# Macaron transformer block: gated FFN, causal rotary attention, gated FFN

A Trainium2 kernel in raw Bass, and a series of changes to it. Each change is traced through the code, then its result is given.

The kernel runs a gated feed-forward phase, causal attention over 16 groups of four heads, and a second feed-forward phase on 4 × 1024 rows of width 256. `timetable` declares every piece of work with a place, a model duration and an `after` list, and `settle` simulates the five engines to fix each engine's order and the PSUM bank of each PE piece. Each engine program then walks its own list and emits hand-written semaphore waits, whose values come from `done` by piece name. PE pieces that claim a bank also call `take`, which waits for the pieces that emptied their bank. SBUF tensors are placed by hand, several of them over the same bytes at different times, and internal DRAM tensors carry data that is rearranged or read back later.

## The inputs

The reference program's inputs, by name, type and shape:

~~~text
L0_attn_x: float32 [4, 1024, 256]
L0_attn_Wq: float32 [256, 256]
L0_attn_Wk: float32 [256, 256]
L0_attn_Wv: float32 [256, 256]
L0_attn_Wo: float32 [256, 256]
L0_ffn_gate_w: float32 [704, 256]
L0_ffn_up_w: float32 [704, 256]
L0_ffn_down_w: float32 [256, 704]
L0_ffn_gate_s: float32 [704]
L0_ffn_up_s: float32 [704]
L0_ffn_down_s: float32 [256]
~~~

## The kernel

This version passes the check below. Parts that the changes do not touch are left out, as marked.

~~~python
from contextlib import ExitStack
import numpy as np
import concourse.bass as bass
from concourse import mybir
from concourse.alu_op_type import AluOpType as ALU
F32 = mybir.dt.float32
F32R = mybir.dt.float32r
BF16 = mybir.dt.bfloat16
I32 = mybir.dt.int32
U16 = mybir.dt.uint16
ACT = mybir.ActivationFunctionType
AX = mybir.AxisListType.X
XY = mybir.AxisListType.XY
P = 128
B, T, D = 4, 1024, 256
H, HD = 16, 16
INTER = 704
NT = B * T // P
BT = T // P
NI = 6
GUW = 2 * INTER
NG = 4
GROUPS = B * NG
EPS = 1e-5
BIG = 1e30
GU_COLS = [(0, 384), (384, 768), (768, 1152), (1152, GUW)]
DN_ROWS = [(0, 3), (3, NI)]
VW = 17 * H
QK, PTN, HSLOTS = 3, 3, 8
TURN_POOL = ()
Q_PARTS, K_PARTS = (0, 0, 1), (0, 1, 0)
def gu_part(col):
    return next(i for i, (a, z) in enumerate(GU_COLS) if a <= col < z)
def ld(gr, cc):
    return (f"dma_ld{gr % QK}{cc}", gr, cc)
def turn_of(kind, gr, c2):
    return (f"dma_{kind}{c2}", gr, c2)
def hl_by(ph, c, i):
    return ("pool_hl" if i < NI - 1 else "dve_hl", ph, c, i)
def raises(piece):
    kind, a = piece[0], piece[1:]
    if kind == "act_id":
        return [(kind, 16)]
    if kind in INNER:
        some = INNER[kind]
        if kind == "pool_r" and a[0] not in TURN_POOL:
            some = ()
        if kind == "dve_nm" and a[1] == 0:
            some = some[1:]
        return [(s, 1) for s in some] + [(kind, 1)]
    if kind[:4] == "dma_":
        n = 16
        if kind[:6] in DMAS:
            n *= DMAS[kind[:6]]
        return [(kind, n)]
    return [(kind, 1)]
EMPTIES = {"act_exp": "act_out", "act_o": "act_out", "act_v": "act_out", "act_nt": "act_out", "act_xh": "act_out", "act_qk": "act_out",
           "act_silu": "act_out", "dve_max": "dve_out", "dve_rope": "dve_out", "dve_xl": "dve_out", "dve_h": "dve_out", "dve_t2": "dve_out",
           "dve_xo": "dve_out"}
INNER = {"dve_va": ("dve_bn", "dve_ag"), "dve_nm": ("dve_mn", "dve_nh"), "pool_r": ("pool_ts", "pool_tc"), "dve_flagint": ("dve_flagsum",)}
DMAS = {"dma_ld": 4, "dma_zw": 3, "dma_nm": 2, "dma_oc": 2, "dma_on": 2, "dma_sp": 2, "dma_w2": 2}
def s_units(gr):
    out = []
    for c2 in range(2):
        for t in range(4 * c2, 4 * c2 + 4):
            for ch in range(c2 + 1):
                for u in ("a",) if ch == c2 and t % 4 < 2 else (0, 1):
                    out.append((gr, t, ch, u))
    return out
def s_width(t, ch):
    return 512 if ch < t // 4 else (t % 4 + 1) * P
def units_of(c2, j):
    return ("a",) if j - 4 * c2 > 1 else (0, 1)
def e_units(gr, c2):
    return [(gr, c2, j, u) for j in range(4 * c2 + 4) for u in units_of(c2, j)]
def e_skip(c2, j):
    return max(j - 4 * c2, 0) * P
LAG = {"PE": 200, "ACT": 190, "DVE": 150, "POOL": 120, "SP": 1900}
ENGINES = {"pe": "PE", "act": "ACT", "dve": "DVE", "pool": "POOL", "dma": "SP"}
def act_ns(n):
    return 50 + n / 1.2
def dve_ns(n):
    return 65 + n / 0.96
def pool_ns(n):
    return 90 + n * 2.37
class Timetable:
    def __init__(self):
        self.place, self.ns, self.after, self.room, self.empties, self.mode, self.bytes = {}, {}, {}, {}, {}, {}, {}
        self.slot, self.prior, self.rings = {}, {}, {}
        self.order = {e: [] for e in ("PE", "ACT", "DVE", "POOL", "SP")}
        self.bank, self.emptied, self.began = {}, {}, {}
    def add(self, place, ns, *piece, after=(), room=None, empties=(), mode="full", size=0):
        assert piece not in self.place, piece
        self.place[piece], self.ns[piece], self.after[piece] = place, ns, [x for x in after if x]
        self.room[piece], self.empties[piece], self.mode[piece], self.bytes[piece] = room, empties, mode, size
    def ring(self, name, size, item):
        had = self.rings.setdefault(name, [])
        self.slot[name, item] = len(had) % size
        self.prior[name, item] = had[-size] if len(had) >= size else None
        had.append(item)
    def settle(self):
# ... lines 102 to 110 left out
        def offer(piece):
            ready[engine[piece]].append((self.place[piece], number[piece], piece))
# ... lines 113 to 127 left out
        def choose(e):
            if e != "PE":
                if not ready[e]:
                    return None
                item = min(ready[e])
                ready[e].remove(item)
                return item[2], ()
            best = None
            held = {kind: sum(h is not None and h[0] == kind for h in holders) for kind in QUOTA}
            first = next((x for x in by_place if x not in self.began), by_place[-1])
            for item in ready[e]:
                if item[0] > self.place[first] + WINDOW or held.get(item[2][0], 0) + 2 > QUOTA.get(item[2][0], 9):
                    continue
                kind = item[2][0]
                cost = item[0] + (0 if self.mode[item[2]] == mode[0] else MODE_PLACE) - URGE.get(kind, (0,) * 9)[held.get(kind, 0)]
                if best is None or (cost, item) < best[:2]:
                    got = rooms(item[2])
                    if got is not None:
                        best = (cost, item, got)
            if best is None:
                return None
            ready[e].remove(best[1])
            return best[1][2], best[2]
        todo = len(self.place)
        while todo or ends:
            over = sorted(x for x in ends if x[0] <= now)
            ends = [x for x in ends if x[0] > now]
            for _, _, piece in over:
                for use in self.empties[piece]:
                    for b in self.bank[use]:
                        holders[b], drain[b] = None, piece
                for x in next_ones.get(piece, ()):
                    left[x] -= 1
                    if not left[x]:
                        offer(x)
            for e in self.order:
                while free[e] <= now:
                    got = choose(e)
                    if got is None:
                        break
                    piece, banks = got
                    ns = self.ns[piece]
                    if e == "PE":
                        if self.room[piece] and self.room[piece][0] == "with":
                            self.bank[piece] = self.bank[self.room[piece][1]]
# ... lines 173 to 179 left out
                                    self.bank[piece + (hh,)] = (b,)
                        if self.mode[piece] != mode[0]:
                            ns += MODE_NS[mode[0], self.mode[piece]]
                            mode[0] = self.mode[piece]
                        ns += WAIT_NS * (len({engine[x] for x in self.emptied.get(piece, ())}) - 1 > 0)
                    free[e] = now + ns
                    end = free[e] + LAG[e]
                    if e == "SP":
                        dma_free = max(dma_free, free[e]) + self.bytes[piece] / DMA_RATE
                        end = dma_free + LAG[e]
                    self.order[e].append(piece)
                    self.began[piece] = now
                    ends.append((end, number[piece], piece))
                    todo -= 1
            later = [free[e] for e in self.order if free[e] > now and ready[e]] + [x[0] for x in ends]
            if not later:
                assert not todo, [(p, [x for x in self.after[p] if x not in self.began]) for p in self.place if p not in self.began][:12]
                break
            now = min(later)
        self.length = now
MODE_PLACE, WAIT_NS, DMA_RATE, WINDOW = 1.0, 80, 200.0, 60.0
MODE_NS = {("full", "half"): 190, ("col", "half"): 110, ("half", "full"): 30, ("half", "col"): 30, ("full", "col"): 60, ("col", "full"): 60}
AHEAD = 4.0
URGE = {"pe_s": (12, 12, 12, 12, 4, 0, 0), "pe_st": (12, 12, 8, 8, 0, 0, 0)}
QUOTA = {"pe_s": 5, "pe_st": 5}
def x_ready(who, c):
    if who == "f1":
        return [("dma_x00",), ("dma_x02",)] if c == 0 else [(f"dma_x{c}",)]
    if who == "a":
        return [("pool_x", 1, c, 0), ("pool_x", 1, c, 1)]
    return [("dve_xo", c // 2, 2 * (c % 2)), ("dve_xo", c // 2, 2 * (c % 2) + 1)]
def x_users(who, c):
    if who == "a":
        return [("pe_qk", c // 2, c % 2, w, ab) for w in range(2) for ab in range(2)] + [("pe_v", c // 2, c % 2, 3)]
    return [("pe_u", int(who[1]), c, NI - 1)]
def pt_slot_of(c2, j):
    if c2 == 0:
        return (0, 1, 2, 1)[j], (0, 0, 0, 384)[j]
    return (3, 4, 5, 6, 7, 8, 9, 8)[j], (0, 0, 0, 0, 0, 0, 0, 384)[j]
PT_USES = 10
def pt_before(gr, c2, j):
    n = PT_USES * gr + pt_slot_of(c2, j)[0] - PTN
    if n < 0:
        return None
    g, s = divmod(n, PT_USES)
    return ("pe_pv", g, 0 if s < 3 else 1, (0, 1, 1, 0, 0, 1, 1, 2, 3, 3)[s])
def timetable():
    p = Timetable()
    add = p.add
    F = 16.4
    f1 = [12 + F * c + (8 if c else 0) for c in range(9)]
    G = 27.5
    at0 = f1[8] + 4
    A = [at0 + G * gr for gr in range(GROUPS + 2)]
    f2 = [A[GROUPS] + 2 + F * c for c in range(9)]
    def loads():
        n = 0
        for name, size in (("x00", 0.26), ("x02", 0.26), ("rg0", 0.4), ("rg1", 0.4), ("rg2", 0.4), ("rg3", 0.26), ("gs", 0), ("us", 0),
                           ("rd0", 0.4), ("rd1", 0.4), ("x1", 0.5), ("ds", 0.13), ("x2", 0.5), ("rq", 0.8), ("ro", 0.26), ("x3", 0.5),
                           ("mk", 0.2), ("cos", 0.5), ("sin", 0.5), ("x4", 0.5), ("x5", 0.5), ("x6", 0.5), ("x7", 0.5)):
            add(-100 + n, 600, "dma_" + name, size=size * 0.6e6)
            n += 1
            if name == "x1":
                for m in range(6):
                    add(-100 + n, 600, f"dma_wc{m}", after=[(f"dma_rg{m}" if m < 4 else f"dma_rd{m - 4}",)], size=0.24e6)
                    n += 1
        add(-101, 100, "act_id")
    def x_pass(who, c, at):
        p.ring(*(("XA", 1) if (who, c // 2) == ("a", 0) else ("X", 2)), (who, c))
        p.ring("ST", 2, (who, c))
        p.ring("XN", 1, (who, c))
        st, xn, x = p.prior["ST", (who, c)], p.prior["XN", (who, c)], p.prior["XA" if (who, c // 2) == ("a", 0) else "X", (who, c)]
        add(at, 1900, "dve_va", who, c, after=x_ready(who, c) + ([("act_xn",) + st] if st else []))
        add(at, 1070, "pool_rs", who, c, after=[("dve_va", who, c)])
        add(at, 110, "dve_nb", who, c, after=[("pool_rs", who, c)])
        add(at + 2, 4 * 491, "act_xn", who, c, after=[("dve_nb", who, c)] + ([("pe_xT",) + xn + (1,)] if xn else []))
        for kt in range(2):
            add(at + 4, 400, "pe_xT", who, c, kt, after=[("act_xn", who, c), ("act_id",)] + (x_users(*x) if x else []), room=(1,))
            add(at + 5, act_ns(512), "act_xh", who, c, kt, after=[("pe_xT", who, c, kt)] + (x_users(*x) if x else []))
            add(at + 5, dve_ns(512), "dve_xl", who, c, kt, after=[("act_xh", who, c, kt)], empties=[("pe_xT", who, c, kt)])
    def x_in(who, c):
        return [(s, who, c, kt) for kt in range(2) for s in ("act_xh", "dve_xl")]
    def weights():
# ... lines 263 to 273 left out
        add(f1[1], 2400, "dma_sp", after=[(f"dma_wc{n}",) for n in range(6)], size=2.2e6)
    def consts():
        add(-100, 200, "pool_const")
        add(-10, 2600, "pool_v1", 0)
    def ffn(ph, c, at):
        who, last = f"f{ph}", []
        def wcopy(col):
            return [(f"dma_wc{gu_part(col)}",)] if ph == 1 else []
        for i in range(NI):
            key = at + 2.25 * i
            w = [("pe_branch",)] if ph == 1 else [("dma_w2",)]
            p.ring("G" + who, 2, (ph, c, i))
            p.ring("h" + who, HSLOTS, (ph, c, i))
            g, h = p.prior["G" + who, (ph, c, i)], p.prior["h" + who, (ph, c, i)]
            room = [("pe_dn", ph, h[1], 1, 1)] if h else [("pe_st", GROUPS - 2, 1, 7, "a")] if ph == 2 else []
            first = [("pe_st", GROUPS - 1, 1, 7, "a")] + [("act_exp", GROUPS - 1, 1, 7, "a", hh) for hh in range(2)] if ph == 2 and c == 0 else []
            room += first + ([("dve_h",) + g] if g else [])
            if i < NI - 1:
                add(key, 925, "pe_g", ph, c, i, after=x_in(who, c) + w + room + wcopy(2 * P * i), room=(1,))
            add(key + 1, 925, "pe_u", ph, c, i, after=x_in(who, c) + w + room + wcopy(2 * P * i + P * (i < NI - 1)), room=(1,))
            gate = ("pe_g" if i < NI - 1 else "pe_u", ph, c, i)
            add(key + 1, 586, "act_silu", ph, c, i, after=[gate] + ([("dve_h",) + g] if g else []) + first,
                empties=[gate] if i < NI - 1 else [])
            add(key + 2, 774, "dve_h", ph, c, i, after=[("act_silu", ph, c, i), ("pe_u", ph, c, i)] + ([hl_by(*g)] if g else []),
                empties=[("pe_u", ph, c, i)])
            add(key + 2, 550, "act_hh", ph, c, i, after=[("dve_h", ph, c, i)] + room)
            add(key + 3, pool_ns(512) if i < NI - 1 else dve_ns(512), *hl_by(ph, c, i), after=[("act_hh", ph, c, i)])
            last += [("act_hh", ph, c, i), hl_by(ph, c, i)]
        w = [("pe_branch",)] if ph == 1 else [("dma_w2",)]
        for pr in range(2):
            key = at + F + 1.5 + 5 * pr
            add(key, 1320, "pe_dn", ph, c, pr, 0, after=last + w + [("dma_wc4",), ("dma_wc5",)], room=(1,))
            add(key + 1, 1320, "pe_dn", ph, c, pr, 1, after=[("pe_dn", ph, c, pr, 0)], room=("with", ("pe_dn", ph, c, pr, 0)))
            p.ring("T2" + who, 2, (ph, c, pr))
            t2 = p.prior["T2" + who, (ph, c, pr)]
            add(key + 2, dve_ns(512) + 100, "dve_t2", ph, c, pr,
                after=[("pe_dn", ph, c, pr, 1), ("dma_ds",)] + ([("pool_x",) + t2] if t2 else [("pe_st", GROUPS - 1, 1, 7, "a")] if ph == 2 else []),
                empties=[("pe_dn", ph, c, pr, 0)])
            add(key + 2, pool_ns(512), "pool_x", ph, c, pr, after=[("dve_t2", ph, c, pr)])
            if ph == 2:
                add(key + 2, 600, "dma_out", c, pr, after=[("pool_x", ph, c, pr)], size=2.6e5)
    ffn1_end = [("pe_u", 1, 7, NI - 1), ("pe_dn", 1, 7, 1, 1), ("pool_x", 1, 7, 0), ("pool_x", 1, 7, 1), ("dma_sp",)]
    split = [("pool_wl", n) for n in ("q", "o")] + [("act_mk",)] + [x for n in range(6) for x in ((f"dma_wc{n}",), ("dve_flag", n))]
    def qkv(b, cc, at, z):
        c = 2 * b + cc
        key = lambda n: at + 6 + (z - at - 6) * n / 7
        x_pass("a", c, at)
        for w in range(2):
            p.ring("T", 1, (b, cc, w))
            was = p.prior["T", (b, cc, w)]
            for ab in range(2):
                add(key(2 * w + ab), 1385, "pe_qk", b, cc, w, ab, after=x_in("a", c) + [("act_wh", "q"), ("pool_wl", "q")] + ([("pool_zl",) + was] if was else split), room=(1,))
            banks_of = [("pe_qk", b, cc, w, ab) for ab in range(2)]
            free = [("act_zh",) + was, ("pool_zl",) + was] if was else split
            if b in TURN_POOL:
                for ab in range(2):
                    add(key(2 * w + ab), act_ns(512), "act_qk", b, cc, w, ab, after=banks_of[ab:ab + 1] + free, empties=banks_of[ab:ab + 1])
                turned = [("act_qk", b, cc, w, ab) for ab in range(2)]
            else:
                add(key(2 * w + 1), 4 * dve_ns(512), "dve_rope", b, cc, w, after=banks_of + free + [("dma_cos",), ("dma_sin",)], empties=banks_of)
                turned = [("dve_rope", b, cc, w)]
            add(key(2 * w + 1.3), (6 if b in TURN_POOL else 2) * pool_ns(512), "pool_r", b, cc, w, after=turned + [("dma_cos",), ("dma_sin",)])
            add(key(2 * w + 2), act_ns(1024), "act_zh", b, cc, w, after=[("pool_r", b, cc, w)] + ([("dma_zw",) + was] if was else []))
            add(key(2 * w + 2), pool_ns(1024), "pool_zl", b, cc, w, after=[("act_zh", b, cc, w)])
            add(key(2 * w + 2), 1800, "dma_zw", b, cc, w, after=[("act_zh", b, cc, w), ("pool_zl", b, cc, w)], size=1.57e6)
        for i in range(4):
            pr = i // 2
            room = (1,) if i % 2 == 0 else ("with", ("pe_v", b, cc, i - 1))
            add(key(4 + 0.5 * i), 715, "pe_v", b, cc, i, after=x_in("a", c) + [("act_wh", "q"), ("pool_wl", "q")] + ([("pe_v", b, cc, i - 1)] if i % 2 else [("pool_v1", b % 2)] + ([("pe_pv", NG * (b - 2) + NG - 1, 1, 3)] if b >= 2 else [])), room=room)
            if i % 2:
                add(key(4 + 0.5 * i), act_ns(512) + 60, "act_v", b, cc, pr, after=[("pe_v", b, cc, i), ("pool_v1", b % 2)]
                    + ([("pe_pv", NG * (b - 2) + NG - 1, 1, 3)] if b >= 2 else []), empties=[("pe_v", b, cc, i - 1)])
    def buffers(k):
        add(A[0] - 5, 1200, f"dma_on{k}", after=split if k == 0 else ffn1_end)
    def bring(gr):
        b = gr // NG
        for cc in range(2):
            room = [("pe_st", gr - QK, 1, 7, "a")] if gr >= QK else split if gr == 0 else ffn1_end
            add(A[gr] - 2 * G + 10 * cc, 2400, *ld(gr, cc), after=[("dma_zw", b, cc, 0), ("dma_zw", b, cc, 1)] + room, size=0.79e6)
# ... lines 353 to 381 left out
    def heads(gr, at, z):
# ... lines 383 to 386 left out
        for unit, n in zip(units, cost):
# ... lines 388 to 399 left out
            if u != 0:
                done_by = [("act_exp", gr, c2, j, u2, hh) for u2 in units_of(c2, j) for hh in range(2)]
                if j >= 4 * c2:
                    add(key + 1, 640, "pool_mask", gr, c2, j, after=done_by)
                    done_by.append(("pool_mask", gr, c2, j))
                if j % 2 == 0:
                    before = done_by
                else:
                    w = sum({0: 790, 128: 600, 256: 420, 384: 250}[e_skip(c2, i)] for i in (j - 1, j))
                    first = j == 1
                    add(key + 2.2, w, "pe_pv", gr, c2, j // 2, after=before + done_by + ([] if first else [("pe_pv", gr, c2, j // 2 - 1)])
                        + [("act_v", b, x, pr) for x in range(c2 + 1) for pr in range(2)],
                        room=(1,) if first else ("with", ("pe_pv", gr, c2, 0)), mode="col")
            if (j, u) == (4 * c2 + 3, "a"):
                n = 2 * gr + c2
# ... lines 415 to 428 left out
    def oproj(b, c2, at, z):
        ready = [(s, b, gp, c2) for gp in range(2) for s in ("act_lh", "pool_ll")] + [("act_wh", "o"), ("pool_wl", "o")]
        for i in range(4):
            t = 4 * c2 + i
            key = at + (z - at) * i / 4
            add(key, 715, "pe_o", b, t, after=ready + ([("pe_o", b, t - 1)] if t % 2 else []), room=("with", ("pe_o", b, t - 1)) if t % 2 else (1,))
            if t % 2:
                add(key + 1, dve_ns(512), "dve_xo", b, t // 2, after=[("pe_o", b, t)], empties=[("pe_o", b, t - 1)])
# ... lines 437 to 460 left out
        else:
            maxima(gr, A[gr - 1], A[gr] - 1)
        heads(gr, A[gr], A[gr + 1])
    for b in range(B):
        oproj(b, 0, A[NG * b + NG] + 1, A[NG * b + NG] + 9)
        oproj(b, 1, A[NG * b + NG] + 9, A[NG * b + NG] + 20)
    add(A[12], 2400, "dma_w2", after=[("dma_zw", 3, 1, 0), ("dma_zw", 3, 1, 1), ("pe_v", 3, 1, 3), ("act_v", 3, 1, 1), ("pe_pv", 11, 1, 3), ("dma_sp",)], size=2.2e6)
    for c in range(8):
        ffn(2, c, f2[c])
    p.settle()
    return p
class Engine:
    def __init__(self, name, sems, done):
        self.name, self.sems, self.done, self.met, self.eng = name, sems, done, {}, None
    def wait_ge(self, sem, *step):
        value = self.done[(sem,) + step]
        sem = EMPTIES.get(sem, sem)
        if self.met.get(sem, 0) < value:
            self.met[sem] = value
            self.eng.wait_ge(self.sems[sem], value)
def macaron(nc, x_in, wgu, wd, wqkv, wo, gsc, usc, dsc, ident_in, cos_in, sin_in, mask_in, out):
    ctx = ExitStack()
    with ctx:
        cursor = [16512]
        def place(name, shape, dt=F32, at=None):
            size = int(np.prod(shape[1:])) * (2 if dt == BF16 else 4)
            off = cursor[0] if at is None else at
# ... lines 488 to 491 left out
            return t
        def lay(at, *items):
            made = []
            for name, shape, dt in items:
                made.append(place(name, shape, dt, at=at))
                at += (int(np.prod(shape[1:])) * (2 if dt == BF16 else 4) + 31) // 32 * 32
            return made, at
        psum = ctx.enter_context(nc.psum_tensor("psum", [P, 8, 512], F32))
        X = place("X", [P, NT, D])
        IDT = place("IDT", [P, P])
        COS = place("COS", [P, T])
        SIN = place("SIN", [P, T])
        DS = place("DS", [P, D])
        GS = place("GS", [P, NI])
        US = place("US", [P, NI])
        EB = place("EB", [P, 2, P], BF16)
        MB = place("MB", [P, P + 64], BF16)
        CST = place("CST", [P, 8])
        NH, ONE, FS = CST[:, 0:4], CST[:, 4:5], CST[0:1, 5:6]
        FL = place("FL", [P, 16])
        FLAG = place("FLAG", [1, 2], I32)
        ST, MV = ([place(f"{n}{i}", [P, 4, s]) for i in range(2)] for n, s in (("ST", 6), ("MV", 2)))
        ROW = place("ROW", [P, 2, 3, 4])
        VE, RS, NB = ([ROW[:, i, n, :] for i in range(2)] for n in range(3))
        NP = [place(f"NP{i}", [P, 2, BT, 4]) for i in range(2)]
        NM = [place(f"NM{i}", [P, 2, 2, 2, 2, 4], F32R) for i in range(2)]
        NMT = [place(f"NMT{i}", [32, P], F32R) for i in range(2)]
        SU, RC = ([place(f"{n}{i}", [P, 16]) for i in range(2)] for n in ("SU", "RC"))
        ONES = place("ONES", [2, 32], F32R)
        WOH = place("WOH", [P, 2, D], F32R)
        WOL = place("WOL", [P, 2, D], F32R)
        XN = place("XN", [P, 4, D])
        XH = [place(f"XH{i}", [P, 2, 512], F32R) for i in range(2)]
        XL = [place(f"XL{i}", [P, 2, 512], F32R) for i in range(2)]
        w2 = cursor[0]
        WQH = place("WQH", [P, 2, 768], F32R)
        WQL = place("WQL", [P, 2, 768], F32R)
        raw = cursor[0]
        TR = place("TR", [P, 4, 512])
        ZH = place("ZH", [P, 2, 512], F32R)
        ZL = place("ZL", [P, 2, 512], F32R)
        V0 = place("V0", [P, BT * VW + 16])
        qk0 = cursor[0]
        Q = [place("Q0", [P, 2, T], F32R)]
        K = [place("K0", [P, 2, T], F32R)]
# ... lines 537 to 543 left out
        (V1,), at = lay(at, ("V1", [P, BT * VW + 16], F32))
        V = [V0, V1]
        OS, at = lay(at, *((f"OS{i}", [P, 512], F32) for i in range(2)))
        oc_at = at
        OC, at = lay(oc_at, *((f"{n}{i}", [P, 512], F32) for i in range(4) for n in ("OC", "SC")))
        OP, _ = lay(oc_at, *((f"{n}{i}", [P, 512], F32R) for i in range(4) for n in ("OL", "OH")))
        WG, WD, G, HF, T2, HH, HL = ({} for _ in range(7))
        big = (("WG", [P, 2, GUW], F32R), ("WD", [P, NI, D], F32R))
        small = tuple((f"{n}{i}", [P, 512], F32) for n in ("G", "HF", "T2") for i in range(2))
        rows = tuple((f"{n}{i}", [P, 512], F32R) for i in range(HSLOTS) for n in ("HH", "HL"))
        for ph, spots in ((1, (zone, None, None)), (2, (w2, qk0, zone))):
            at = None
            got = []
            for spot, items in zip(spots, (big, small, rows)):
                made, at = lay(at if spot is None else spot, *((f"{n}_f{ph}", s, d) for n, s, d in items))
                got.append(made)
            WG[ph], WD[ph] = got[0]
            G[ph], HF[ph], T2[ph] = got[1][0:2], got[1][2:4], got[1][4:6]
            HH[ph], HL[ph] = got[2][0::2], got[2][1::2]
            if ph == 1:
                (xh, xl), _ = lay(at, ("XH2", [P, 2, 512], F32R), ("XL2", [P, 2, 512], F32R))
                XH.append(xh)
                XL.append(xl)
        (RG,), at = lay(raw, ("RG", [P, 2, GUW], F32))
        (RD, RQ, RO, MK), at = lay(qk0, ("RD", [P, NI, D], F32), ("RQ", [P, 2, 768], F32), ("RO", [P, 2, D], F32), ("MK", [P, 448], F32))
        ZD = nc.dram_tensor("zd", (B, 2, 3, 2, 8, H, T), F32, kind="Internal").ap()
        NMD = nc.dram_tensor("nmd", (2, 32, P), F32, kind="Internal").ap()
        OD = nc.dram_tensor("od", (2, P, 512), F32, kind="Internal").ap()
        RD_ = nc.dram_tensor("rd_", (2, 4, 512), F32, kind="Internal").ap()
        WGD = nc.dram_tensor("wgd", (P, 2, GUW), F32, kind="Internal").ap()
        WDD = nc.dram_tensor("wdd", (P, NI, D), F32, kind="Internal").ap()
        def f32(ap):
            return ap.bitcast(F32)
# ... lines 577 to 583 left out
        for name in ("PE", "ACT", "DVE", "POOL", "SP"):
            for piece in plan.order[name]:
                for signal, by in raises(piece):
                    sem = EMPTIES.get(signal, signal)
                    if sem not in sems:
                        sems[sem] = ctx.enter_context(nc.semaphore(sem))
# ... lines 590 to 592 left out
        S = sems | {signal: sems[sem] for signal, sem in EMPTIES.items() if sem in sems}
        def bank(*use):
            return psum[:, plan.bank[use][0], :]
        def pair(*use):
            return bank(*use).rearrange("p (a n) -> p a n", a=2)
        def x_ring(who, c):
            return "XA" if (who, c // 2) == ("a", 0) else "X"
        def x_slot(who, c):
            return 2 if x_ring(who, c) == "XA" else slot["X", (who, c)]
        def tile_of(who, c, i):
            return 4 * c + i
        def wait_weights(e):
            for n in ("q", "o"):
                e.wait_ge("pool_wl", n)
            e.wait_ge("act_mk")
            for n in range(6):
                e.wait_ge("dve_flag", n)
                e.wait_ge(f"dma_wc{n}")
        def wait_ffn1(e):
            e.wait_ge("pe_u", 1, 7, NI - 1)
            e.wait_ge("pe_dn", 1, 7, 1, 1)
            for pr in range(2):
                e.wait_ge("pool_x", 1, 7, pr)
            e.wait_ge("dma_sp")
        def wait_qk_buffer(e, gr):
            if gr >= QK:
                e.wait_ge("pe_st", gr - QK, 1, 7, "a")
            elif gr:
                wait_ffn1(e)
            else:
                wait_weights(e)
        def wait_x_rows(e, who, c):
            was = prior[x_ring(who, c), (who, c)]
            if was:
                for piece in x_users(*was):
                    e.wait_ge(*piece)
        def wait_x_in(e, who, c, kt):
            e.wait_ge("act_xh", who, c, kt)
            e.wait_ge("dve_xl", who, c, kt)
        def wait_gu_weights(e, ph, col):
            if ph == 2:
                e.wait_ge("dma_w2")
            else:
                e.wait_ge(f"dma_wc{gu_part(col)}")
        def h_lanes(i):
            return (slice(0, P), slice(0, P)) if i < NI - 1 else (slice(0, 64), slice(64, P))
        def pt_view(gr, c2, j):
            s, off = pt_slot_of(c2, j)
            w = 512 - e_skip(c2, j)
            return PT[(PT_USES * gr + s) % PTN][:, 4 * off:4 * off + 4 * w].rearrange("p (h n) -> p h n", h=4)
        def shift_parts(gr, c2, part):
            return NM[gr % 2][:, c2, :, part, :, :].rearrange("p a b t -> p t a b")
        def tensor_program(e, todo, general):
            tn = nc.tensor
            def take(piece):
                for was in sorted(emptied.get(piece, ()), key=lambda was: -done[was]):
                    e.wait_ge(*was)
            def three(dst, terms, last):
                for m, (x, w) in enumerate(terms):
                    ins = tn.matmul(dst, x, w, start=(m == 0), stop=(m == len(terms) - 1))
                ins.then_inc(S[last], 1)
            for piece in todo:
                kind, a = piece[0], piece[1:]
                if kind == "pe_xT":
                    who, c, kt = a
                    e.wait_ge("act_id")
                    e.wait_ge("act_xn", who, c)
                    take(piece)
                    for i in range(4):
                        ins = tn.transpose(bank(*piece)[:, i * P:(i + 1) * P], XN[:, i, kt * P:(kt + 1) * P], IDT[:, :])
                    ins.then_inc(S["pe_xT"], 1)
                elif kind in ("pe_g", "pe_u"):
                    ph, c, i = a
                    who = f"f{ph}"
                    k = x_slot(who, c)
                    col = 2 * P * i + (P if kind == "pe_u" and i < NI - 1 else 0)
                    wait_gu_weights(e, ph, col)
                    take(piece)
                    for kt in range(2):
# ... lines 672 to 678 left out
                elif kind == "pe_flag":
                    e.wait_ge("dve_flags")
                    e.wait_ge("pool_const")
                    take(piece)
                    tn.matmul(bank(*piece)[0:1, 0:6], ONE, FL[:, 8:14], start=True, stop=True).then_inc(S["pe_flag"], 1)
                elif kind == "pe_dn":
                    ph, c, pr, tt = a
# ... lines 686 to 699 left out
                    for n, (part, i) in enumerate(terms):
                        h, w = part[:, rows], WD[ph][:, i, :]
                        ins = tn.matmul(dst, f32(h) if general else h, f32(w) if general else w, start=(n == 0), stop=(n == len(terms) - 1))
                    ins.then_inc(S["pe_dn"], 1)
                elif kind == "pe_qk":
                    b, cc, w, ab = a
                    c = 2 * b + cc
                    k, cols = x_slot("a", c), slice((2 * w + ab) * P, (2 * w + ab + 1) * P)
                    e.wait_ge("act_wh", "q")
                    e.wait_ge("pool_wl", "q")
                    take(piece)
                    for kt in range(2):
                        wait_x_in(e, "a", c, kt)
                    three(bank(*piece), [(wp[:, kt, cols], x[k][:, kt, :]) for kt in range(2) for wp, x in ((WQH, XH), (WQH, XL), (WQL, XH))], "pe_qk")
                elif kind == "pe_v":
# ... lines 715 to 717 left out
                    e.wait_ge("act_wh", "q")
                    e.wait_ge("pool_wl", "q")
                    if i % 2 == 0:
                        take(piece)
# ... lines 722 to 725 left out
                elif kind == "pe_s":
# ... lines 727 to 730 left out
                    e.wait_ge(*ld(gr, c2))
                    e.wait_ge("act_mk")
                    take(piece)
                    o, w = n - P, max(n, 256)
# ... lines 735 to 744 left out
                                dst = pair(*piece, hh)[:, :, o + 64 * half:o + P]
                                m = m.unsqueeze(1).broadcast_to([64, 2, P - 64 * half])
                            else:
                                dst = bank(*piece, hh)[:, o + 64 * half:o + P]
                            ins = tn.matmul(dst, EB[r, half, :], m, start=False, stop=(half == 1))
                    ins.then_inc(S["pe_s"], 1)
                elif kind == "pe_nT":
                    gr, c2 = a
                    e.wait_ge("dve_nm", gr, c2)
                    take(piece)
                    src = f32(NM[gr % 2][:, c2, :, :, :, :]).rearrange("p a b c t -> p (a b c t)")
                    tn.transpose(bank(*piece)[0:32, 0:P], src, IDT[:, :]).then_inc(S["pe_nT"], 1)
                elif kind == "pe_st":
                    gr, c2, j, u = a
                    k, skip = gr % QK, e_skip(c2, j)
                    base = min(skip, 256)
                    e.wait_ge(f"dma_on{k}")
                    e.wait_ge(*ld(gr, c2))
                    e.wait_ge(*ld(gr, j // 4))
                    e.wait_ge(*turn_of("nm", gr, c2))
                    take(piece)
                    for p in ((0, 1) if u == "a" else (u,)):
# ... lines 767 to 771 left out
                elif kind == "pe_pv":
# ... lines 773 to 776 left out
                    for j in (2 * jj, 2 * jj + 1):
# ... lines 778 to 780 left out
                        for u in units_of(c2, j):
                            for hh in range(2):
                                e.wait_ge("act_exp", gr, c2, j, u, hh)
                        e.wait_ge("act_v", b, j // 4, j % 4 // 2)
                        for h in (3, 2, 1, 0):
                            col = VW * j + 17 * (4 * g + h)
                            ins = tn.matmul(bank(*piece)[32 * h:32 * h + 32, skip:512], V[b % 2][:, col:col + 32], pt_view(gr, c2, j)[:, h, :],
                                            start=(j == 0), stop=(j == 4 * c2 + 3))
                    ins.then_inc(S["pe_pv"], 1)
                elif kind == "pe_o":
                    b, t = a
                    c2, rows = t // 4, slice(t % 4 * P, (t % 4 + 1) * P)
                    e.wait_ge("act_wh", "o")
                    e.wait_ge("pool_wl", "o")
                    if t % 2 == 0:
                        take(piece)
# ... lines 797 to 803 left out
        def scalar_program(e):
            sc = nc.scalar
            for piece in plan.order["ACT"]:
                kind, a = piece[0], piece[1:]
                if kind == "act_id":
                    sc.dma_start(IDT[:, :], ident_in).then_inc(S["act_id"], 16)
                elif kind == "act_wh":
                    n = a[0]
                    e.wait_ge(f"dma_r{n}")
                    src, dst = (RQ, WQH) if n == "q" else (RO, WOH)
                    sc.activation(dst[:, :, :], src[:, :, :], ACT.Copy).then_inc(S["act_wh"], 1)
                elif kind == "act_mk":
                    e.wait_ge("dma_mk")
                    sc.activation(EB[:, :, :], MK[:, 0:256].rearrange("p (a n) -> p a n", a=2), ACT.Copy)
                    sc.activation(MB[:, :], MK[:, 256:448], ACT.Copy).then_inc(S["act_mk"], 1)
                elif kind == "act_xn":
                    who, c = a
# ... lines 821 to 823 left out
                    if was:
                        e.wait_ge("pe_xT", *was, 1)
                    for i in range(4):
                        ins = sc.activation(XN[:, i, :], X[:, tile_of(who, c, i), :], ACT.Identity,
                                            bias=NB[k][:, i:i + 1], scale=RS[k][:, i:i + 1])
                    ins.then_inc(S["act_xn"], 1)
                elif kind == "act_xh":
                    who, c, kt = a
                    e.wait_ge("pe_xT", *a)
                    wait_x_rows(e, who, c)
                    sc.activation(XH[x_slot(who, c)][:, kt, :], bank("pe_xT", *a), ACT.Copy).then_inc(S["act_xh"], 1)
                elif kind == "act_silu":
                    ph, c, i = a
# ... lines 837 to 843 left out
                    elif ph == 2:
                        e.wait_ge("pe_st", GROUPS - 1, 1, 7, "a")
                    sc.activation(G[ph][slot[f"Gf{ph}", a]][ul, :], bank(*gate)[gl, :], ACT.Silu, scale=GS[gl, i:i + 1]).then_inc(S["act_silu"], 1)
                elif kind == "act_hh":
                    ph, c, i = a
# ... lines 849 to 851 left out
                    if was:
                        e.wait_ge("pe_dn", ph, was[1], 1, 1)
                    elif ph == 2:
                        e.wait_ge("pe_st", GROUPS - 2, 1, 7, "a")
                    sc.activation(HH[ph][slot[f"hf{ph}", a]][ul, :], HF[ph][slot[f"Gf{ph}", a]][ul, :], ACT.Copy).then_inc(S["act_hh"], 1)
                elif kind == "act_zh":
                    b, cc, w = a
                    was = prior["T", a]
                    e.wait_ge("pool_r", *a)
                    if was:
                        e.wait_ge("dma_zw", *was)
                    sc.activation(ZH[:, :, :], TR[:, 0:2, :], ACT.Copy).then_inc(S["act_zh"], 1)
                elif kind == "act_qk":
                    b, cc, w, ab = a
                    was = prior["T", (b, cc, w)]
                    e.wait_ge("pe_qk", *a)
                    e.wait_ge("pool_zl", *was)
                    sc.activation(TR[:, ab, :], bank("pe_qk", *a), ACT.Copy).then_inc(S["act_qk"], 1)
                elif kind == "act_v":
                    b, cc, pr = a
                    j = 4 * cc + 2 * pr
                    e.wait_ge("pe_v", b, cc, 2 * pr + 1)
                    e.wait_ge("pool_v1", b % 2)
                    if b >= 2:
                        e.wait_ge("pe_pv", NG * (b - 2) + NG - 1, 1, 3)
                    dst = V[b % 2][:, 0:BT * VW].rearrange("p (j h n) -> p j h n", j=BT, n=17)[:, j:j + 2, :, 0:HD]
                    sc.activation(dst, bank("pe_v", b, cc, 2 * pr).rearrange("p (j h n) -> p j h n", j=2, n=HD), ACT.Copy).then_inc(S["act_v"], 1)
                elif kind == "act_nt":
                    gr, c2 = a
                    e.wait_ge("pe_nT", *a)
                    if gr:
                        e.wait_ge(*turn_of("nw", gr - 1, c2))
                    sc.activation(NMT[c2][:, :], bank("pe_nT", *a)[0:32, 0:P], ACT.Copy).then_inc(S["act_nt"], 1)
                elif kind == "act_exp":
                    gr, c2, j, u, hh = a
                    skip = e_skip(c2, j)
                    was = pt_before(gr, c2, j)
                    e.wait_ge("pe_st", gr, c2, j, u)
                    if was:
# ... lines 891 to 895 left out
                    else:
                        src, dst = bank("pe_st", *a)[:, skip:512], pt_view(gr, c2, j)[:, 2 * hh + u, :]
                    sc.activation(dst, src, ACT.Exp, scale=0.25).then_inc(S["act_exp"], 1)
                elif kind == "act_o":
                    gr, c2 = a
                    e.wait_ge("pe_pv", gr, c2, 2 * c2 + 1)
                    if gr:
                        e.wait_ge(*turn_of("ow", gr - 1, c2))
                    else:
                        wait_ffn1(e)
                    sc.activation(OS[c2][:, :], bank("pe_pv", gr, c2, 0), ACT.Copy).then_inc(S["act_o"], 1)
                elif kind == "act_lh":
                    b, gp, c2 = a
                    e.wait_ge("pool_on", *a)
                    n = 2 * (2 * gp + c2)
                    sc.activation(OP[n + 1][:, :], OC[n][:, :], ACT.Copy).then_inc(S["act_lh"], 1)
        def vector_program(e):
            ve = nc.vector
            for piece in plan.order["DVE"]:
                kind, a = piece[0], piece[1:]
                if kind == "dve_va":
# ... lines 917 to 919 left out
                    for ready in x_ready(who, c):
                        e.wait_ge(*ready)
                    if was:
                        e.wait_ge("act_xn", *was)
# ... lines 924 to 930 left out
                    e.wait_ge("dve_ag", *a)
                    ve.tensor_scalar(VE[k], MV[k][:, :, 1], EPS, None, ALU.add).then_inc(S["dve_va"], 1)
                elif kind == "dve_nb":
                    who, c = a
# ... lines 935 to 937 left out
                elif kind == "dve_xl":
                    who, c, kt = a
                    e.wait_ge("act_xh", *a)
                    k = x_slot(who, c)
                    ve.tensor_tensor(XL[k][:, kt, :], bank("pe_xT", *a), f32(XH[k][:, kt, :]), ALU.subtract).then_inc(S["dve_xl"], 1)
                elif kind == "dve_flag":
                    n = a[0]
# ... lines 945 to 1258 left out
        def _(eng):
            sp.eng = eng
            sync_program(sp)
        @block.gpsimd
        def _(eng):
            pool.eng = eng
            gpsimd_program(pool)
        @block.scalar
        def _(eng):
            act.eng = eng
            scalar_program(act)
        @block.vector
        def _(eng):
            dve.eng = eng
            vector_program(dve)
# ... lines 1274 to 1288 left out
def rope_tables():
    half = HD // 2
    inv = (np.float32(1.0) / np.power(np.float32(10000.0), np.arange(half, dtype=np.float32) / np.float32(half)))
    fr = np.arange(T, dtype=np.float32)[:, None] * inv.astype(np.float32)[None, :]
    c, s = np.cos(fr).astype(np.float32), np.sin(fr).astype(np.float32)
    return np.repeat(c.T, H, axis=0), np.repeat(s.T, H, axis=0)
def kernel(**inputs):
# ... lines 1296 to 1337 left out
    args = [nc.dram_tensor(n, v.shape, mybir.dt.from_np(v.dtype), kind="ExternalInput").ap() for n, v in arrays.items()]
    out = nc.dram_tensor("out", (B, T, D), F32, kind="ExternalOutput").ap()
# ... lines 1340 to 1343 left out
~~~

## The check

Each version is built for the chip and then run in the instruction-level simulator with its race detector on. The run must end, and the outputs must be finite and agree with the reference within bounds. A version can fail by a data race (a PSUM bank conflict among them), a semaphore race, a deadlock, NaN or inf, wrong values, a read of memory that it has not written, or a refusal by the build. The simulator fills memory that was never written with NaN and refuses most reads of bytes that still belong to an earlier tile.

## Change 1, to the kernel above

~~~diff
--- before.py
+++ after.py
@@ -237,11 +237,11 @@
         for name, size in (("x00", 0.26), ("x02", 0.26), ("rg0", 0.4), ("rg1", 0.4), ("rg2", 0.4), ("rg3", 0.26), ("gs", 0), ("us", 0),
                            ("rd0", 0.4), ("rd1", 0.4), ("x1", 0.5), ("ds", 0.13), ("x2", 0.5), ("rq", 0.8), ("ro", 0.26), ("x3", 0.5),
                            ("mk", 0.2), ("cos", 0.5), ("sin", 0.5), ("x4", 0.5), ("x5", 0.5), ("x6", 0.5), ("x7", 0.5)):
-            add(-100 + n, 600, "dma_" + name, size=size * 0.6e6)
+            add(-100 + n, 600, "dma_" + name, size=size * 1e6)
             n += 1
             if name == "x1":
                 for m in range(6):
-                    add(-100 + n, 600, f"dma_wc{m}", after=[(f"dma_rg{m}" if m < 4 else f"dma_rd{m - 4}",)], size=0.24e6)
+                    add(-100 + n, 600, f"dma_wc{m}", after=[(f"dma_rg{m}" if m < 4 else f"dma_rd{m - 4}",)], size=0.4e6)
                     n += 1
         add(-101, 100, "act_id")
     def x_pass(who, c, at):
~~~

The change raises the estimated byte counts that `loads` gives the load and `dma_wc` pieces, so `settle` may choose other engine orders and PSUM banks. Two things are to be checked: whether the waits written in the engine programs cover every hazard in whatever order `settle` returns, and whether no engine's new order puts a piece ahead of one that its own waits need.

Both edited numbers are `size` arguments. In `settle` they enter the clock through `dma_free = max(dma_free, free[e]) + self.bytes[piece] / DMA_RATE`, so the `rg0` load lasts 2000 ns of model time instead of 1200. No `after` list, SBUF address or written wait changes. The programs fetch thresholds by piece, `value = self.done[(sem,) + step]`, so a piece that moves takes its count with it. `wait_gu_weights` still names the `dma_wc` copy of its own columns, `act_xh` names its `pe_xT` and the last users of its slot, and a PE piece that gets another bank waits in `take` for the pieces in `emptied`. The printed waits are tied to pieces, not to positions.

In the loop of `settle`, `offer(x)` is called when `left[x]` reaches zero, once every `after` entry has ended in the model. Most of the waits have twins there: `pe_g` and `pe_u` list `wcopy(...)`, `act_zh` lists `pool_r` and the prior `dma_zw`, `act_v` lists `pool_v1` and the older `pe_pv`. Waits that point only backwards along one timeline cannot close a circle, and slower loads give another such timeline.

Verdict: it passes the check.

Result: the version passed the check.

## Change 2, to the kernel above

~~~diff
--- before.py
+++ after.py
@@ -39,6 +39,8 @@
     return ("pool_hl" if i < NI - 1 else "dve_hl", ph, c, i)
 def raises(piece):
     kind, a = piece[0], piece[1:]
+    if kind == "pe_warm":
+        return []
     if kind == "act_id":
         return [(kind, 16)]
     if kind in INNER:
@@ -148,11 +150,28 @@
                 return None
             ready[e].remove(best[1])
             return best[1][2], best[2]
-        todo = len(self.place)
+        todo, spent, warms = len(self.place), [], 0
+        def warm():
+            last = sum(min(z, now) - max(a, now - WARM_SPAN) for a, z in spent if z > now - WARM_SPAN)
+            open_ = [b for b in range(8) if holders[b] is None]
+            if ("act_id",) not in warmed or not open_ or last >= WARM_SHARE * WARM_SPAN or not ready_later():
+                return None
+            b = open_[-1]
+            piece = ("pe_warm", warms)
+            self.ns[piece], self.mode[piece], self.room[piece], self.empties[piece] = (430 if now < WARM_COLD else 220), mode[0], None, ()
+            self.place[piece], self.after[piece] = 0, [("act_id",)]
+            number[piece], engine[piece] = len(number), "PE"
+            self.bank[piece], self.emptied[piece] = (b,), [drain[b]] if drain[b] else []
+            return piece
+        def ready_later():
+            return any(x not in self.began for x in by_place[-1:])
+        warmed = set()
         while todo or ends:
             over = sorted(x for x in ends if x[0] <= now)
             ends = [x for x in ends if x[0] > now]
             for _, _, piece in over:
+                if piece == ("act_id",):
+                    warmed.add(piece)
                 for use in self.empties[piece]:
                     for b in self.bank[use]:
                         holders[b], drain[b] = None, piece
@@ -163,6 +182,15 @@
             for e in self.order:
                 while free[e] <= now:
                     got = choose(e)
+                    if got is None and e == "PE":
+                        piece = warm()
+                        if piece:
+                            warms += 1
+                            free[e] = now + self.ns[piece]
+                            spent.append((now, free[e]))
+                            self.order[e].append(piece)
+                            self.began[piece] = now
+                            break
                     if got is None:
                         break
                     piece, banks = got
@@ -183,6 +211,8 @@
                             mode[0] = self.mode[piece]
                         ns += WAIT_NS * (len({engine[x] for x in self.emptied.get(piece, ())}) - 1 > 0)
                     free[e] = now + ns
+                    if e == "PE":
+                        spent[:] = [x for x in spent if x[1] > now - WARM_SPAN] + [(now, now + self.ns[piece] * BUSY[self.mode[piece]])]
                     end = free[e] + LAG[e]
                     if e == "SP":
                         dma_free = max(dma_free, free[e]) + self.bytes[piece] / DMA_RATE
@@ -191,15 +221,19 @@
                     self.began[piece] = now
                     ends.append((end, number[piece], piece))
                     todo -= 1
-            later = [free[e] for e in self.order if free[e] > now and ready[e]] + [x[0] for x in ends]
+            later = [free[e] for e in self.order if free[e] > now and (ready[e] or e == "PE" and todo)] + [x[0] for x in ends]
+            if todo and free["PE"] <= now:
+                later.append(now + 100)
             if not later:
                 assert not todo, [(p, [x for x in self.after[p] if x not in self.began]) for p in self.place if p not in self.began][:12]
                 break
             now = min(later)
         self.length = now
-MODE_PLACE, WAIT_NS, DMA_RATE, WINDOW = 1.0, 80, 200.0, 60.0
+MODE_PLACE, WAIT_NS, DMA_RATE, WINDOW = 1.14, 80, 200.0, 56.5
 MODE_NS = {("full", "half"): 190, ("col", "half"): 110, ("half", "full"): 30, ("half", "col"): 30, ("full", "col"): 60, ("col", "full"): 60}
-AHEAD = 4.0
+AHEAD = 4.3
+WARM_SPAN, WARM_SHARE, WARM_COLD = 2700.0, 0.59, 10000.0
+BUSY = {"full": 0.92, "half": 0.8, "col": 1.0}
 URGE = {"pe_s": (12, 12, 12, 12, 4, 0, 0), "pe_st": (12, 12, 8, 8, 0, 0, 0)}
 QUOTA = {"pe_s": 5, "pe_st": 5}
 def x_ready(who, c):
@@ -405,7 +439,7 @@
                 if j % 2 == 0:
                     before = done_by
                 else:
-                    w = sum({0: 790, 128: 600, 256: 420, 384: 250}[e_skip(c2, i)] for i in (j - 1, j))
+                    w = sum({0: 865, 128: 652, 256: 438, 384: 250}[e_skip(c2, i)] for i in (j - 1, j))
                     first = j == 1
                     add(key + 2.2, w, "pe_pv", gr, c2, j // 2, after=before + done_by + ([] if first else [("pe_pv", gr, c2, j // 2 - 1)])
                         + [("act_v", b, x, pr) for x in range(c2 + 1) for pr in range(2)],
@@ -653,7 +687,12 @@
                 ins.then_inc(S[last], 1)
             for piece in todo:
                 kind, a = piece[0], piece[1:]
-                if kind == "pe_xT":
+                if kind == "pe_warm":
+                    e.wait_ge("act_id")
+                    take(piece)
+                    r = slice(0, 64) if plan.mode[piece] == "half" else slice(0, P)
+                    tn.matmul(bank(*piece)[:, 0:P], IDT[r, :], IDT[r, :], start=True, stop=True)
+                elif kind == "pe_xT":
                     who, c, kt = a
                     e.wait_ge("act_id")
                     e.wait_ge("act_xn", who, c)
~~~

The change lets `settle` insert `pe_warm` matmuls of `IDT` into idle PE time, and retunes several planning constants and the `pe_pv` cost. Two things are to be checked: whether each bank that `warm` picks holds no live data once the wait on `drain[b]` has passed, and whether the resulting engine orders stay free of circular waits, with semaphore counts matching `raises`.

`warm` picks `open_[-1]` among banks with `holders[b] is None`. A used bank gets there when the piece that empties it ends, and that piece becomes `drain[b]`. The new branch waits for it through `take(piece)`, so no live data is overwritten. `raises` returns `[]` and the branch has no `then_inc`, so counts agree; `act_id` and the drain ended earlier in the model, so no circle arises.

The next write to that bank is what decides. `warm` leaves `holders[b]` and `drain[b]` as they were, so a following `pe_st` can receive the same bank, and its `take` names the drains of its banks, never the `pe_warm`. In "half" mode `r = slice(0, 64)` puts the warm-up on the row tile at partition 0, writing all 128 output partitions. Q and K are `[P, 2, T]` for four heads, and `act_exp` reads head `2 * hh + u`, so the `hh` = 1 matmul of a unit contracts the rows from partition 64 and writes up to 512 columns.

The Trainium skill (PSUM — Partial Sum Buffer) says that different row tiles writing one bank and quadrant collide and that software must order them. Here nothing does.

Verdict: it fails with a data race.

Result: the version failed with a data race.

~~~text
PsumBankConflict: PSUM bank conflict (core 0): PE WRITE(psum) and the earlier PE WRITE(psum) both use PSUM bank 5, partitions 0-31, and nothing orders them: the earlier instruction is PE instruction #1258 and engine PE is only synchronized with PE instructions through #1254. PSUM collision: two Tensor Engine matmuls from different row tiles (stationary operands at SBUF partitions 0 and 64, tiling mode 64x128) write the same PSUM bank quadrant (partitions 0-127 and 0-127) without ordering. The PE array runs different row tiles of one tiling mode concurrently; on trn2 this is NRT error 1004 (PSUM_COLLISION) at 4 or more fp32 columns per matmul and silently wrong sums at 1-2 columns. Order the two with a semaphore wait, or put them on different banks. (neuron-cc's scheduler fences such pairs, in a pass concourse does not run; Tile serializes the accesses to each PSUM bank.)
[cut]
~~~

## Change 3, to the kernel above

~~~diff
--- before.py
+++ after.py
@@ -39,6 +39,8 @@
     return ("pool_hl" if i < NI - 1 else "dve_hl", ph, c, i)
 def raises(piece):
     kind, a = piece[0], piece[1:]
+    if kind == "pe_warm":
+        return []
     if kind == "act_id":
         return [(kind, 16)]
     if kind in INNER:
@@ -148,11 +150,28 @@
                 return None
             ready[e].remove(best[1])
             return best[1][2], best[2]
-        todo = len(self.place)
+        todo, spent, warms = len(self.place), [], 0
+        def warm():
+            last = sum(min(z, now) - max(a, now - WARM_SPAN) for a, z in spent if z > now - WARM_SPAN)
+            open_ = [b for b in range(8) if holders[b] is None]
+            if ("act_id",) not in warmed or not open_ or last >= WARM_SHARE * WARM_SPAN or not ready_later():
+                return None
+            b = open_[-1]
+            piece = ("pe_warm", warms)
+            self.ns[piece], self.mode[piece], self.room[piece], self.empties[piece] = (430 if now < WARM_COLD else 220), mode[0], None, ()
+            self.place[piece], self.after[piece] = 0, [("act_id",)]
+            number[piece], engine[piece] = len(number), "PE"
+            self.bank[piece], self.emptied[piece] = (b,), [drain[b]] if drain[b] else []
+            return piece
+        def ready_later():
+            return any(x not in self.began for x in by_place[-1:])
+        warmed = set()
         while todo or ends:
             over = sorted(x for x in ends if x[0] <= now)
             ends = [x for x in ends if x[0] > now]
             for _, _, piece in over:
+                if piece == ("act_id",):
+                    warmed.add(piece)
                 for use in self.empties[piece]:
                     for b in self.bank[use]:
                         holders[b], drain[b] = None, piece
@@ -163,6 +182,15 @@
             for e in self.order:
                 while free[e] <= now:
                     got = choose(e)
+                    if got is None and e == "PE":
+                        piece = warm()
+                        if piece:
+                            warms += 1
+                            free[e] = now + self.ns[piece]
+                            spent.append((now, free[e]))
+                            self.order[e].append(piece)
+                            self.began[piece] = now
+                            break
                     if got is None:
                         break
                     piece, banks = got
@@ -183,6 +211,8 @@
                             mode[0] = self.mode[piece]
                         ns += WAIT_NS * (len({engine[x] for x in self.emptied.get(piece, ())}) - 1 > 0)
                     free[e] = now + ns
+                    if e == "PE":
+                        spent[:] = [x for x in spent if x[1] > now - WARM_SPAN] + [(now, now + self.ns[piece] * BUSY[self.mode[piece]])]
                     end = free[e] + LAG[e]
                     if e == "SP":
                         dma_free = max(dma_free, free[e]) + self.bytes[piece] / DMA_RATE
@@ -191,15 +221,19 @@
                     self.began[piece] = now
                     ends.append((end, number[piece], piece))
                     todo -= 1
-            later = [free[e] for e in self.order if free[e] > now and ready[e]] + [x[0] for x in ends]
+            later = [free[e] for e in self.order if free[e] > now and (ready[e] or e == "PE" and todo)] + [x[0] for x in ends]
+            if todo and free["PE"] <= now:
+                later.append(now + 100)
             if not later:
                 assert not todo, [(p, [x for x in self.after[p] if x not in self.began]) for p in self.place if p not in self.began][:12]
                 break
             now = min(later)
         self.length = now
-MODE_PLACE, WAIT_NS, DMA_RATE, WINDOW = 1.0, 80, 200.0, 60.0
+MODE_PLACE, WAIT_NS, DMA_RATE, WINDOW = 1.14, 80, 200.0, 56.5
 MODE_NS = {("full", "half"): 190, ("col", "half"): 110, ("half", "full"): 30, ("half", "col"): 30, ("full", "col"): 60, ("col", "full"): 60}
-AHEAD = 4.0
+AHEAD = 4.3
+WARM_SPAN, WARM_SHARE, WARM_COLD = 2700.0, 0.59, 10000.0
+BUSY = {"full": 0.92, "half": 0.8, "col": 1.0}
 URGE = {"pe_s": (12, 12, 12, 12, 4, 0, 0), "pe_st": (12, 12, 8, 8, 0, 0, 0)}
 QUOTA = {"pe_s": 5, "pe_st": 5}
 def x_ready(who, c):
@@ -653,7 +687,12 @@
                 ins.then_inc(S[last], 1)
             for piece in todo:
                 kind, a = piece[0], piece[1:]
-                if kind == "pe_xT":
+                if kind == "pe_warm":
+                    e.wait_ge("act_id")
+                    take(piece)
+                    r = slice(0, 64) if plan.mode[piece] == "half" else slice(0, P)
+                    tn.matmul(bank(*piece)[:, 0:P], IDT[r, :], IDT[r, :], start=True, stop=True)
+                elif kind == "pe_xT":
                     who, c, kt = a
                     e.wait_ge("act_id")
                     e.wait_ge("act_xn", who, c)
~~~

The change lets `settle` fill idle PE time with `pe_warm` matmuls of `IDT` and retunes `MODE_PLACE`, `WINDOW` and `AHEAD`, leaving the `pe_pv` cost alone. Two things are to be checked: whether every bank given to a `pe_warm` piece has been fully read before the matmul overwrites it, and whether the hand-written waits cover all hazards, without deadlock, in the new orders.

`warm` runs when `choose` gives the PE nothing, and it can add a piece when the PE's busy time over the last 2700 ns is below 0.59 × 2700 = 1593 ns. The bank `b` has `holders[b] is None`, and `self.emptied[piece]` holds `drain[b]`, the piece, if any, that last read it out. `take(piece)` waits for that piece before the matmul, so the overwritten data is dead. That drain and `act_id` have already ended in the model, and `raises` gives `[]` for a branch without `then_inc`, so no deadlock follows.

The hand-written waits miss one hazard. `warm` never marks `b` as held, so `b` can go to the next `pe_st`, which waits in `take` only for the drains of its banks; the `pe_warm` raises no semaphore of its own. With `plan.mode[piece] == "half"` the warm-up uses `IDT[0:64]`, the lower row tile, and writes columns 0 to 127. At `j` = 4 * `c2` + 1 `e_skip` is 128, and the `hh` = 1 matmul of unit `u` = 1, on the upper 64 rows of Q and K, writes columns 128 to 511.

Disjoint columns do not help: the Trainium skill (PSUM — Partial Sum Buffer) states the collision between row tiles per bank and quadrant, and both matmuls write all 128 partitions. They may overlap in time, and the bank collides.

Verdict: it fails with a data race.

Result: the version failed with a data race.

~~~text
PsumBankConflict: PSUM bank conflict (core 0): PE WRITE(psum) and the earlier PE WRITE(psum) both use PSUM bank 0, partitions 0-31, and nothing orders them: the earlier instruction is PE instruction #1371 and engine PE is only synchronized with PE instructions through #1368. PSUM collision: two Tensor Engine matmuls from different row tiles (stationary operands at SBUF partitions 0 and 64, tiling mode 64x128) write the same PSUM bank quadrant (partitions 0-127 and 0-127) without ordering. The PE array runs different row tiles of one tiling mode concurrently; on trn2 this is NRT error 1004 (PSUM_COLLISION) at 4 or more fp32 columns per matmul and silently wrong sums at 1-2 columns. Order the two with a semaphore wait, or put them on different banks. (neuron-cc's scheduler fences such pairs, in a pass concourse does not run; Tile serializes the accesses to each PSUM bank.)
[cut]
~~~
